# A change to a kernel

A Trainium2 kernel in raw Bass. Each change is traced through the code before it is run; then its result is given, and at the end why.

## The inputs

From the reference program:

~~~python
kernel_name = 'mk_seq_postln_d1_jaxref_r4_6d01df'
~~~

The reference program's inputs, by name, type and shape:

~~~text
L0_attn_x: float32 [16, 512, 256]
L0_attn_Wq: float32 [256, 256]
L0_attn_bq: float32 [256]
L0_attn_Wk: float32 [256, 256]
L0_attn_bk: float32 [256]
L0_attn_Wv: float32 [256, 256]
L0_attn_bv: float32 [256]
L0_attn_Wo: float32 [256, 256]
L0_attn_bo: float32 [256]
L0_ffn_wqkv: float32 [2, 256, 1536]
L0_ffn_q_scale: float32 [2, 64]
L0_ffn_k_scale: float32 [2, 64]
L0_ffn_wo: float32 [2, 512, 256]
L0_ffn_ln_g: float32 [2, 256]
L0_ffn_ln_b: float32 [2, 256]
L0_ffn_w1: float32 [2, 256, 1364]
L0_ffn_b1: float32 [2, 1364]
L0_ffn_w2: float32 [2, 682, 256]
L0_ffn_b2: float32 [2, 256]
~~~

## The kernel

This version passes the check below. Parts that the changes do not touch are left out, as marked.

~~~python
from contextlib import ExitStack
import numpy as np
import concourse.bass as bass
from concourse import mybir
F32 = mybir.dt.float32
F32R = mybir.dt.float32r
BF16 = mybir.dt.bfloat16
ACT = mybir.ActivationFunctionType
ALU = mybir.AluOpType
AX = mybir.AxisListType
P = 128
SEQS, SEQ, CH = 16, 512, 256
TILES = SEQ // P
CT = CH // P
# ... lines 15 to 19 left out
def need(engine, sem, value):
    if not (isinstance(value, int) and value <= 0):
        engine.wait_ge(sem, value)
# ... lines 23 to 26 left out
def head_attention(nc, ctx, x_in, w, x_out, consts, W0=None, raw=None):
    ident, identr, half = consts["ident"], consts["identr"], consts["minus_half"]
    ones_row, minus_identb = consts["ones_row"], consts["minus_identb"]
    def sb(name, shape, dtype=F32):
        return ctx.enter_context(nc.sbuf_tensor("a_" + name, shape, dtype))
    def sem(name):
        return ctx.enter_context(nc.semaphore("a_" + name))
# ... lines 34 to 48 left out
    oT = [sb(f"oT{i}", [P, CT, P]) for i in range(2)]
    resid = [sb(f"r{i}", [P, CH]) for i in range(2)]
    stats, carrier, mv = sb("stats", [P, 6]), sb("carrier", [P, 1]), [sb(f"mv{i}", [P, 2]) for i in range(2)]
    vareps, rstd = ([sb(f"{n}{i}", [P, 1]) for i in range(2)] for n in ("ve", "rs"))
# ... lines 53 to 79 left out
    s_oT = sem("oT")
# ... lines 81 to 111 left out
    def _(sp):
# ... lines 113 to 125 left out
        sp.dma_start(bo_row[:], w["bo"].unsqueeze(0)).then_inc(s_w, 16)
# ... lines 127 to 132 left out
        def one(n, par, r):
            for u in units_of(n):
                if u == X_AT and exists(n) and exists(n + 1):
                    need(sp, s_r, TILES * n)
# ... lines 137 to 151 left out
    def _(pool):
        def sum_heads(n, u):
            U = UNITS * n + u
            e = probs[u % NE]
            need(pool, s_zt, 2 * U)
# ... lines 157 to 159 left out
            need(pool, s_z, U - 3)
            nc.gpsimd.tensor_tensor(z4[u % 4][:], z8[:, 0:4], z8[:, 4:8], ALU.add).then_inc(s_zt, 1)
        def normalise(n, u):
            e = probs[u % NE][:, DVE_HEADS:]
            pool.wait_ge(s_zi, UNITS * n + u + 1)
            nc.gpsimd.tensor_tensor(e, e, zinv[u % 2][:].unsqueeze(1).to_broadcast([P, HEADS - DVE_HEADS, P]),
                                    ALU.mult).then_inc(s_pp, 1)
        def rstd_of(n, qt):
            m = TILES * n + qt
            pool.wait_ge(s_st, 3 * m + 3)
            need(pool, s_n, m - 1)
# ... lines 171 to 185 left out
    def _(act):
        def evacuate_xT(n):
            for ct in range(CT):
                act.wait_ge(s_pt, 8 * n + ct + 1)
                nc.scalar.activation(xT[:, ct], B[ct][:], ACT.Copy).then_inc(s_xT, 1)
# ... lines 191 to 200 left out
        for which in range(2):
            for ot, part in PART_ORDER:
                part_of_qk(0, CT * which + ot, part)
        def one(n, par, r):
            for u in units_of(n):
                if exists(n):
                    U = UNITS * n + u
                    need(act, s_av, U - NE + 1)
                    for b in range(4):
                        hs = slice(4 * b, 4 * b + 4)
# ... lines 211 to 213 left out
                if uu % TILES == TILES - 1 and exists(nn):
                    qt = uu // TILES
                    act.wait_ge(s_av, UNITS * nn + uu + 1)
                    need(act, s_Y, TILES * nn + qt - 1)
                    nc.scalar.activation(oT[qt % 2][:], O[:], ACT.Copy).then_inc(s_oT, 1)
# ... lines 219 to 225 left out
    def _(dve):
        def evacuate_v(n, par, j):
            need(dve, s_av, UNITS * (n - 1))
# ... lines 229 to 231 left out
            for e in range(2):
                last = nc.vector.tensor_tensor(
                    v_pad[par][:, 2 * j:2 * j + 2, :, 48 * e:48 * e + HDIM], src[:, :, :, e],
                    bias[:, :, e].unsqueeze(1).to_broadcast([P, 2, HEADS // 2, HDIM]), ALU.add)
# ... lines 236 to 240 left out
        def one(n, par, r):
            for u in units_of(n):
                if exists(n):
                    U = UNITS * n + u
                    dve.wait_ge(s_S, U + 1)
                    need(dve, s_sub, 4 * U - 4)
# ... lines 247 to 249 left out
                if exists(nn):
                    U = UNITS * nn + uu
                    dve.wait_ge(s_z, U + 1)
                    need(dve, s_pp, U - 1)
                    nc.vector.reciprocal(zinv[uu % 2][:], Z).then_inc(s_zi, 1)
                    dve.wait_ge(s_zi, U + 1)
                    e = probs[uu % NE][:, :DVE_HEADS]
                    nc.vector.tensor_tensor(e, e, zinv[uu % 2][:].unsqueeze(1).to_broadcast([P, DVE_HEADS, P]),
                                            ALU.mult).then_inc(s_p, 1)
                nn, back, uu = lagged(n, u, 7, UNITS)
                if uu % TILES == TILES - 1 and exists(nn):
# ... lines 261 to 263 left out
                    need(dve, s_out[qt % 2], 16 * (2 * nn + qt // 2))
                    nc.vector.tensor_scalar(normed[qt % 2][:], resid[qt % 2][:], mv[qt % 2][:, 0:1],
                                            rstd[qt % 2][:, 0:1], ALU.subtract, ALU.mult).then_inc(s_n, 1)
# ... lines 267 to 288 left out
    def _(pe):
        def piece_free(n, piece):
            if piece < 2:
                need(pe, s_vv, 2 * n - 1 + piece)
# ... lines 293 to 296 left out
        def transpose_x(n, par):
            for ct in range(CT):
                piece_free(n, ct)
                for t in range(TILES):
                    last = nc.tensor.transpose(B[ct][:, t * P:(t + 1) * P], x_tok[par][:, t, ct * P:(ct + 1) * P], ident[:])
                last.then_inc(s_pt, 1)
        def project_qk(n, i, k):
# ... lines 304 to 308 left out
            last = nc.tensor.matmul(B[ot][:], (wq, wk)[which][:, k, ot * P:(ot + 1) * P], xT[:, k],
                                    start=(k == 0), stop=(k == CT - 1), skip_group_check=True)
            if k == CT - 1:
                last.then_inc(s_pt, 1)
        def less_part(n, i, part):
            which, ot = divmod(i, CT)
            pe.wait_ge(s_part, part_count(n, i, part))
            nc.tensor.matmul(B[ot][:], minus_identb[:], parts[which][:, part, ot], start=False, stop=True,
                             skip_group_check=True).then_inc(s_less, 1)
        def project_v(n, tile, k):
# ... lines 319 to 321 left out
            last = nc.tensor.matmul(B[j][:, t * CH:(t + 1) * CH], xT[:, k, tile * P:(tile + 1) * P], wv[:, k],
                                    start=(k == 0), stop=(k == CT - 1), skip_group_check=True)
            if t == 1 and k == CT - 1:
                last.then_inc(s_pt, 1)
        def output(n, uu, k):
            qt = uu // TILES
            m = TILES * n + qt
            if k == 0:
                pe.wait_ge(s_oT, m + 1)
                need(pe, s_r, m)
                last_sum = UNITS * n + uu + 3
                pe.wait_ge(s_zi, min(last_sum, UNITS * SEQS) if isinstance(n, int) else last_sum)
                nc.tensor.matmul(Y, ones_row[0:1, :], bo_row[0:1, :], start=True, stop=False, skip_group_check=True)
            last = nc.tensor.matmul(Y, oT[qt % 2][:, k], wo[:, k], start=False, stop=(k == CT - 1),
                                    skip_group_check=True)
            if k == CT - 1:
                last.then_inc(s_Y, 1)
        def project(n, u, k):
            if exists(n) and exists(n + 1):
                for i, part in parts_at(u - 1):
                    if k == 0 and part < PARTS - 1:
                        less_part(n + 1, i, part)
                if u in QK_AT:
                    project_qk(n + 1, QK_AT.index(u), k)
                if u in V_AT:
                    project_v(n + 1, V_AT.index(u), k)
# ... lines 348 to 360 left out
        def one(n, par, r):
            for u in units_of(n):
                if exists(n):
# ... lines 364 to 368 left out
                    for h in range(HEADS):
                        if h % 4 == 0:
                            need(pe, s_exp, 4 * U - 3 + h // 4)
# ... lines 372 to 376 left out
                if exists(nn):
                    U = UNITS * nn + uu
                    pe.wait_ge(s_zt, 2 * U + 2)
                    need(pe, s_zi, U)
# ... lines 381 to 383 left out
                    for j in range(4):
                        last = nc.tensor.matmul(Z, ident[:], z4[uu % 4][:, j], start=(j == 0), stop=(j == 3),
                                                skip_group_check=True)
                    last.then_inc(s_z, 1)
                nn, back, uu = lagged(n, u, 3, UNITS)
                if exists(nn):
                    qt, kt = uu // TILES, uu % TILES
                    pn = par if not back else 1 - par
                    if kt == 0:
                        need(pe, s_oT, TILES * nn + qt)
# ... lines 394 to 396 left out
                    for t in range(CT):
                        if t == DVE_HEADS // JH:
                            pe.wait_ge(s_pp, UNITS * nn + uu + 1)
                        for e in range(2):
                            for g in range(4):
                                last = nc.tensor.matmul(
                                    O[32 * g:32 * g + 32, t], v_pad[pn][:, kt, 4 * t + g, 32 * e:32 * e + 32],
                                    probs[uu % NE][:, JH * t + 2 * g + e], start=(kt == 0 and t == 0 and e == 0),
                                    stop=(kt == TILES - 1 and e == 1 and t == 1), tile_position=(0, 32 * g),
                                    skip_group_check=True)
                    last.then_inc(s_av, 1)
                project(n, u, 0)
                if exists(n):
                    U = UNITS * n + u
                    pe.wait_ge(s_nm, U + 1)
                    for b in range(4):
                        last = nc.tensor.matmul(S[:, 4 * b:4 * b + 4], identr[:],
                                                negmax[u % 2][:].unsqueeze(1).to_broadcast([P, 4, P]),
                                                start=False, stop=True, skip_group_check=True)
                        last.then_inc(s_sub, 1)
                project(n, u, 1)
# ... lines 418 to 425 left out
def make_constants(nc, ctx):
    def sb(name, shape, dtype=F32):
        return ctx.enter_context(nc.sbuf_tensor("c_" + name, shape, dtype))
    c = {"ident": sb("ident", [P, P]), "identr": sb("identr", [P, P], F32R),
# ... lines 430 to 432 left out
    with nc.Block() as block:
        @block.gpsimd
        def _(pool):
            nc.gpsimd.memset(c["minus_half"][:], -0.5).then_inc(s_i, 1)
            nc.gpsimd.memset(c["ones_row"][:], 1.0).then_inc(s_i, 1)
            nc.gpsimd.memset(c["ident"][:], 0.0).then_inc(s_i, 1)
            pool.wait_ge(s_i, 3)
            nc.gpsimd.affine_select(out=c["ident"][:], in_=c["ident"][:], compare_op=ALU.not_equal, fill=1.0, base=0,
                                    pattern=[[-1, P]], channel_multiplier=1).then_inc(s_i, 1)
        @block.vector
        def _(dve):
            dve.wait_ge(s_i, 4)
            nc.vector.tensor_copy(c["identr"][:], c["ident"][:]).then_inc(s_i, 1)
            nc.vector.tensor_copy(c["identb"][:], c["ident"][:]).then_inc(s_i, 1)
            nc.vector.tensor_scalar(c["minus_identb"][:], c["ident"][:], -1.0, None, ALU.mult).then_inc(s_i, 1)
# ... lines 448 to 450 left out
LHEADS, LDIM = 8, 64
INNER = LHEADS * LDIM
HID = int(CH * 4 * 2 / 3)
CHUNKS = -(-HID // P)
HC = -(-HID // CHUNKS)
LAST = HID - (CHUNKS - 1) * HC
# ... lines 457 to 459 left out
PAIRS = INNER // P
IH = INNER // P
def layer_of(n):
    return n // SEQS
def load_layer(nc, ctx, tag):
    def sb(name, shape, dtype=F32):
        return ctx.enter_context(nc.sbuf_tensor(f"w{tag}_" + name, shape, dtype))
    return {"o": sb("o", [P, IH, CH]), "w2": sb("w2", [P, CHUNKS, CH]),
# ... lines 468 to 477 left out
        engine.dma_start(out, src).then_inc(sem, 16)
    load(dst["o"][:], w["wo2"][layer].rearrange("(k p) o -> p k o", p=P))
    load(dst["w2"][0:HC, 0:CHUNKS - 1], w["w2"][layer, 0:full].rearrange("(k p) o -> p k o", p=HC))
    load(dst["w2"][0:LAST, CHUNKS - 1], w["w2"][layer, full:HID])
    load(dst["w2"][LAST:LAST + 1, CHUNKS - 1], w["b2"][layer:layer + 1])
    load(dst["b1"][0:HC], w["b1"][layer])
    for name in ("ln_g", "ln_b"):
        load(dst[name][:], w[name][layer])
def layers(nc, ctx, x_a, x_b, y_out, w, W, raw, consts):
    ident, half, identb = consts["ident"], consts["minus_half"], consts["identb"]
    def sb(name, shape, dtype=F32):
        return ctx.enter_context(nc.sbuf_tensor("b_" + name, shape, dtype))
    def sem(name):
        return ctx.enter_context(nc.semaphore("b_" + name))
    def bank(name, shape=(P, 512)):
        return ctx.enter_context(nc.psum_tensor("b_" + name, list(shape), F32))
    x_tok = [sb(f"x{i}", [P, TILES, CH]) for i in range(2)]
    x2 = [sb(f"x2{i}", [P, TILES, CH]) for i in range(2)]
    base_tab = sb("base_tab", [P, TILES, 4, LDIM])
    tab = [sb("tab0", [P, TILES, 4, LDIM]), base_tab]
    srow = [sb(f"srow{i}", [P, 4, LDIM]) for i in range(LAYERS)]
    mask = [sb(f"mask{i}", [P, 2, P], BF16) for i in range(2)]
    zero_col = sb("zero_col", [P, 1])
    carrier = sb("carrier", [P, 1])
    HIGH, LOW = 0, 1
    wqkv = sb("wqkv", [P, 2, CT, 3 * INNER], F32R)
    w1 = sb("w1", [P, 2, CT, 2 * HID], F32R)
    hT0 = [sb(f"hT0{i}", [P, 2, P], F32R) for i in range(2)]
    hT1 = [sb(f"hT1{i}", [P, 2, P + 2], F32R) for i in range(2)]
    sq = sb("sq", [P, 2, LHEADS, LDIM])
    t1 = [sb(f"t1{i}", [P, LHEADS, LDIM]) for i in range(2)]
    t2 = [sb(f"t2{i}", [P, LHEADS, LDIM]) for i in range(2)]
    ss = sb("ss", [P, 2 * LHEADS])
    ssc = sb("ssc", [P, 2 * LHEADS])
    rn = [sb(f"rn{i}", [P, 2 * LHEADS]) for i in range(2)]
    qT = sb("qT", [P, 2, PAIRS, P], F32R)
    kT = sb("kT", [P, 2, PAIRS, 2, P], F32R)
    v = sb("v", [P, TILES, INNER])
    mx = sb("mx", [P, 4])
    nb = [sb(f"nb{i}", [P, 4]) for i in range(2)]
    probs = [sb(f"p{i}", [P, 4, 2 * P]) for i in range(2)]
# ... lines 519 to 525 stand in the diff
    mv, ve, rstd = ([sb(f"{n}{i}", [P, 2]) for i in range(2)] for n in ("mv", "ve", "rstd"))
    hn = sb("hn", [P, CH])
    hnT = sb("hnT", [P, 2, CT, SEQ], F32R)
    hnT32 = sb("hnT32", [P, CT, P])
    a_sb = [sb(f"a{i}", [P, CHUNKS, 2 * P]) for i in range(2)]
    g_sb = [sb(f"g{i}", [P, CHUNKS, 2 * P]) for i in range(2)]
    xo = [sb(f"xo{i}", [P, 2, CH]) for i in range(2)]
    x0 = [sb(f"x0{i}", [P, 2, CH]) for i in range(2)]
    fstats = sb("fstats", [P, 2, 6])
    fmv, fve, frstd = (sb(n, [P, 2, 2]) for n in ("fmv", "fve", "frstd"))
    y = x0
    X = [bank(f"X{i}") for i in range(3)]
    SB = bank("S", (P, 4, 2 * P))
    M = bank("M")
    F = [bank(f"F{i}", (P, 2, 2 * P)) for i in range(2)]
    s_w = sem("weights")
    s_c = sem("constants")
    s_tab = sem("tables")
    s_x = [sem(f"x_loaded{i}") for i in range(2)]
    s_x0 = [sem(f"x0_loaded{i}") for i in range(2)]
    s_hT = sem("hT")
    s_hTe = sem("hT_evacuated")
    s_hTl = sem("hT_low")
    s_hnl = sem("hnT_low")
    s_raw = sem("raw_weights")
    s_high, s_split = sem("weights_high"), sem("weights_split")
    s_q, s_k, s_v = sem("q"), sem("k"), sem("v")
    s_sq = sem("squares")
    s_ve = sem("v_evacuated")
    s_rot = sem("rot_products")
    s_ss = sem("sums_of_squares")
    s_qr = sem("q_rotated")
    s_ks = sem("k_sum")
    s_rn = sem("norms")
    s_kr = sem("k_rotated")
    s_qkT = sem("qkT")
    s_qkTe = sem("qkT_evacuated")
    s_qkTl = sem("qkT_low")
    s_S = sem("scores")
    s_mx = sem("row_max")
    s_nb = sem("exp_bias")
    s_pr = sem("probs")
    s_PT = sem("probs_transposed")
# ... lines 569 to 577 stand in the diff
    s_st = sem("ln_stats")
    s_rs = sem("ln_rstd")
    s_hn = sem("ln_normed")
    s_F = sem("F")
    s_Fg = sem("F_gate")
    s_Fa = sem("F_value")
    s_ge = sem("gelu")
    s_um = [sem("gated_first"), sem("gated_second")]
    s_w2 = sem("w2")
    s_xo = sem("xo")
    s_fs = sem("final_stats")
    s_fr = sem("final_rstd")
    s_y = sem("y")
    s_stored = [sem(f"stored{i}") for i in range(2)]
    WEIGHTS = 16 * (LAYER_LOADS + 1 + 8)
    block = ctx.enter_context(nc.Block())
    def split_weights(j):
        dst, cols = (wqkv, 3 * INNER) if SPLITS[j][0] == "wqkv" else (w1, 2 * HID)
        return raw[:, :, 0:cols], dst[:, HIGH], dst[:, LOW]
    def split_at(n, w_):
        return {(0, 2): 1, (SEQS - 1, 2): 2, (SEQS, 3): 3}.get((n, w_)) if isinstance(n, int) else None
# ... lines 599 to 603 left out
    def gated(engine, unit, n, w_, t):
# ... lines 605 to 607 left out
        cols = slice(t * P, (t + 1) * P)
        engine.wait_ge(s_ge, 2 * m + h + 1)
        engine.wait_ge(s_Fa, 3 * (TILES * m + 2 * h + 2))
        unit.tensor_tensor(a_sb[h][0:HC, 0:CHUNKS - 1, cols], a_sb[h][0:HC, 0:CHUNKS - 1, cols],
                           g_sb[h][0:HC, 0:CHUNKS - 1, cols], ALU.mult)
        unit.tensor_tensor(a_sb[h][0:LAST, CHUNKS - 1, cols], a_sb[h][0:LAST, CHUNKS - 1, cols],
                           g_sb[h][0:LAST, CHUNKS - 1, cols], ALU.mult).then_inc(s_um[t], 1)
    def tile_exists(t):
        return not isinstance(t, int) or 0 <= t < ALL_TILES
    def seq_exists(n):
        return not isinstance(n, int) or 0 <= n < ALL_SEQS
    def sequences(engine, one):
# ... lines 620 to 623 left out
        for layer, first, end in ((0, 4, SEQS - 2), (1, SEQS + 2, 2 * SEQS - 2)):
            with engine.Fori(0, (end - first) // 2) as i:
                for j in range(2):
                    one(2 * i + (first + j), j, i + first // 2, lambda d: layer)
# ... lines 628 to 632 left out
    def _(sp):
# ... lines 634 to 640 left out
        H = LDIM // 2
# ... lines 642 to 648 left out
        def one(n, par, r, layer):
            for w_ in range(TILES):
# ... lines 651 to 656 left out
                if tile_exists(T - 1):
# ... lines 658 to 675 left out
                if w_ == (2 if isinstance(n, int) and n == SEQS + 1 else 1) and seq_exists(n + 1) and seq_exists(n):
                    need(sp, s_x2, TILES * n)
# ... lines 678 to 680 left out
                    load_x(n + 1, 1 - par, None, layer(1))
                if w_ % 2 == 1:
                    h, d, m = output_half(n, w_)
                    if seq_exists(m) and layer(-d) == LAYERS - 1:
                        sp.wait_ge(s_stored[h], 16 * m)
                        sp.dma_start(x0[h][:], x_a[bass.ts(m - SEQS, 1), h * 2 * P:(h + 1) * 2 * P, :]
                                     .rearrange("a (t p) c -> p (a t) c", p=P)).then_inc(s_x0[h], 16)
                if isinstance(n, int) and n == ALL_SEQS + 1 and w_ == 2:
                    break
        sequences(sp, one)
        for h in range(2):
            sp.wait_ge(s_stored[h], 16 * ALL_SEQS)
    @block.gpsimd
    def _(pool):
        def rotate(t):
            pool.wait_ge(s_rot, 2 * t + 1)
            nc.gpsimd.tensor_tensor(t1[0][:], t1[0][:], t2[0][:], ALU.add).then_inc(s_qr, 1)
            pool.wait_ge(s_rot, 2 * t + 2)
            nc.gpsimd.tensor_tensor(t1[1][:], t1[1][:], t2[1][:], ALU.add).then_inc(s_ks, 1)
        def norms(t, p):
            pool.wait_ge(s_ss, 2 * t + 2)
            need(pool, s_pr, 2 * t - 2)
            nc.gpsimd.tensor_tensor(rn[p][:], ssc[:], half[:], ALU.pow).then_inc(s_rn, 1)
        nc.gpsimd.memset(zero_col[:], 0.0).then_inc(s_c, 1)
        for i in range(2):
            nc.gpsimd.memset(hT1[i][:].bitcast(F32), 0.0).then_inc(s_c, 1)
            nc.gpsimd.memset(a_sb[i][:], 1.0).then_inc(s_c, 1)
            nc.gpsimd.memset(mask[i][:], 0.0).then_inc(s_c, 1)
        nc.gpsimd.memset(hs[:], 0.0).then_inc(s_c, 1)
        pool.wait_ge(s_c, 8)
        for i in range(2):
            nc.gpsimd.affine_select(out=mask[i][:, i], in_=mask[i][:, i], compare_op=ALU.is_ge, fill=MASKED, base=0,
                                    pattern=[[-1, P]], channel_multiplier=1).then_inc(s_c, 1)
            nc.gpsimd.affine_select(out=mask[i][:, 1 - i], in_=mask[i][:, 1 - i], compare_op=ALU.is_ge, fill=MASKED,
                                    base=0, pattern=[[1, P]], channel_multiplier=-1).then_inc(s_c, 1)
        rotate(0)
        norms(0, 0)
        def one(n, par, r, layer):
            for w_ in range(TILES):
                T = TILES * n + w_
                if tile_exists(T - 2):
                    slot = (w_ - 2) % TILES
                    cols = slice(slot * P, (slot + 1) * P)
                    pool.wait_ge(s_hTe, T + 2)
                    nc.gpsimd.tensor_tensor(hnT[:, LOW, :, cols], hnT32[:], hnT[:, HIGH, :, cols], ALU.subtract
                                            ).then_inc(s_hnl, 1)
                if tile_exists(T + 1):
                    rotate(T + 1)
                if tile_exists(T + 1):
                    norms(T + 1, (w_ + 1) % 2)
                if w_ % 2 == 0:
                    h, d, m = finished_half(n, w_)
                    if seq_exists(m) and layer(-d) == LAYERS - 1:
                        j = 2 * (m - SEQS) + h
                        pool.wait_ge(s_fs, 6 * j + 6)
                        nc.gpsimd.tensor_tensor(frstd[:, :, 0], fve[:, :, 0], half[:, 0:2], ALU.pow).then_inc(s_fr, 1)
                if tile_exists(T - 1):
                    p = (w_ + 1) % 2
                    pool.wait_ge(s_st, 4 * (T - 1) + 4)
                    need(pool, s_hn, T - 2)
                    nc.gpsimd.tensor_tensor(rstd[p][:, 0:1], ve[p][:, 0:1], half[:, 0:1], ALU.pow).then_inc(s_rs, 1)
                if w_ % 2 == 0:
                    gated(pool, nc.gpsimd, n, w_, 1)
# ... lines 744 to 747 left out
    def _(act):
        def evacuate_hT(T, n, w_, layer):
            act.wait_ge(s_hT, T + 2)
            if tile_exists(T + 1):
                p = (w_ + 1) % 2
                nc.scalar.activation(hT0[p][:, HIGH], X[2][:, 0:P], ACT.Copy)
                nc.scalar.activation(hT1[p][:, HIGH, 1:P + 1], X[2][:, P:2 * P], ACT.Copy)
                last_col = zero_col[:] if (w_ + 1) % TILES == TILES - 1 else X[2][:, 2 * P - 1:2 * P]
                last = nc.scalar.activation(hT1[1 - p][:, HIGH, 0:1], last_col, ACT.Copy)
            if tile_exists(T - 2):
                n2, w2_ = back(n, w_, 2)
                W2 = W[layer(0 if w_ >= 2 else -1)]
                need(act, s_hnl, T - 2)
# ... lines 761 to 765 left out
        def squares(t):
            act.wait_ge(s_q, t + 1)
            need(act, s_ss, 2 * t - 1)
            nc.scalar.activation(sq[:, 0], X[0][:], ACT.Square).then_inc(s_sq, 1)
            act.wait_ge(s_k, t + 1)
            nc.scalar.activation(sq[:, 1], X[1][:], ACT.Square).then_inc(s_sq, 1)
        def evacuate_v(t, w_):
            act.wait_ge(s_v, t + 1)
            need(act, s_AV, t - 2)
            nc.scalar.activation(v[:, w_], X[2][:], ACT.Copy).then_inc(s_ve, 1)
        def gate(T, i, w_, layer):
            c = 3 * (w_ % 2) + i
            rows = HC if c < CHUNKS - 1 else LAST
            act.wait_ge(s_F, 3 * (T - TILES) + i + 1)
            nc.scalar.activation(g_sb[w_ // 2][0:rows, c], F[i % 2][0:rows, 1], ACT.Identity,
                                 bias=W[layer(-1)]["b1"][0:rows, 1, c:c + 1]).then_inc(s_Fg, 1)
        def split_high(j):
            need(act, s_raw, 16 * j)
            if j == 2:
                act.wait_ge(s_v, TILES * SEQS)
            if j == 3:
                act.wait_ge(s_F, 3 * TILES * SEQS)
            src, high, _ = split_weights(j)
            nc.scalar.activation(high, src, ACT.Copy).then_inc(s_high, 1)
        split_high(0)
        act.wait_ge(s_w, WEIGHTS)
        act.wait_ge(s_c, 12)
        evacuate_hT(-1, -1, 3, lambda d: 0)
        squares(0)
        evacuate_v(0, 0)
        def one(n, par, r, layer):
            for w_ in range(TILES):
                T = TILES * n + w_
                p = w_ % 2
                live, feed = tile_exists(T), seq_exists(n - 1)
                if live:
                    act.wait_ge(s_qkT, 2 * T + 1)
                    nc.scalar.activation(qT[:, HIGH], X[0][:].rearrange("p (b q) -> p b q", q=P), ACT.Copy).then_inc(s_qkTe, 1)
                    act.wait_ge(s_qkT, 2 * T + 2)
                    nc.scalar.activation(kT[:, HIGH, :, p], X[1][:].rearrange("p (b q) -> p b q", q=P), ACT.Copy
                                         ).then_inc(s_qkTe, 1)
                if feed:
                    gate(T, 0, w_, layer)
# ... lines 809 to 816 stand in the diff
                    squares(T + 1)
                if live:
                    act.wait_ge(s_PT, 2 * T + 1)
                    evacuate_PT(w_, 0)
                if w_ % 2 == 0:
                    h, d = (1, 2) if w_ == 0 else (0, 1)
                    m = n - d
                    if seq_exists(m):
                        act.wait_ge(s_Fg, 3 * (TILES * m + 2 * h + 2))
                        nc.scalar.activation(g_sb[h][0:HC, 0:CHUNKS - 1], g_sb[h][0:HC, 0:CHUNKS - 1], ACT.Gelu)
                        nc.scalar.activation(g_sb[h][0:LAST, CHUNKS - 1], g_sb[h][0:LAST, CHUNKS - 1], ACT.Gelu
                                             ).then_inc(s_ge, 1)
                if feed:
                    gate(T, 1, w_, layer)
                if live:
                    exps(T, w_, 1)
                if tile_exists(T + 1):
                    evacuate_v(T + 1, (w_ + 1) % TILES)
                if feed:
                    gate(T, 2, w_, layer)
                if live:
# ... lines 838 to 843 left out
        def keys(w_):
            return slice(0, P) if w_ == 0 else slice(0, 2 * P)
        def exps(T, w_, hf):
            act.wait_ge(s_nb, 2 * T + hf + 1)
            for e in range(2):
                for ps in range(2):
                    i, h = 2 * e + ps, 4 * hf + 2 * ps + e
                    last = nc.scalar.activation(probs[hf][:, i, keys(w_)], SB[:, i, keys(w_)], ACT.Exp,
                                                bias=nb[hf][:, i:i + 1], scale=rn[w_ % 2][:, h:h + 1],
                                                accum_out=rs[w_ % 2][:, h:h + 1])
            last.then_inc(s_pr, 1)
        def evacuate_PT(w_, hf):
            nc.scalar.activation(PT[hf][:, :, keys(w_)], SB[:, :, keys(w_)], ACT.Copy).then_inc(s_PTe, 1)
        sequences(act, one)
    @block.vector
    def _(dve):
        def rot_products(t, w_, layer):
            for i in range(2):
                dve.wait_ge(s_sq, 2 * t + i + 1)
                need(dve, s_qkT, 2 * t - 1 + i)
                src = X[i][:].rearrange("p (h d) -> p h d", d=LDIM)
                rows = tab[layer][:, w_]
                cos = rows[:, 2 * i].unsqueeze(1).to_broadcast([P, LHEADS, LDIM])
                sin = rows[:, 2 * i + 1].unsqueeze(1).to_broadcast([P, LHEADS, LDIM])
                H = LDIM // 2
                nc.vector.tensor_tensor(t1[i][:], src, cos, ALU.mult)
                nc.vector.tensor_tensor(t2[i][:, :, 0:H], src[:, :, H:LDIM], sin[:, :, 0:H], ALU.mult)
                nc.vector.tensor_tensor(t2[i][:, :, H:LDIM], src[:, :, 0:H], sin[:, :, H:LDIM], ALU.mult
                                        ).then_inc(s_rot, 1)
            nc.vector.tensor_reduce(out=ss[:].rearrange("p (a h) -> p a h", a=2), in_=sq[:], axis=AX.X, op=ALU.add
                                    ).then_inc(s_ss, 1)
            dve.wait_ge(s_ss, 2 * t + 1)
            need(dve, s_rn, t)
            nc.vector.tensor_scalar(ssc[:], ss[:], 1e-24, None, ALU.max).then_inc(s_ss, 1)
        def scale_k(t, p):
            dve.wait_ge(s_rn, t + 1)
            nc.vector.tensor_tensor(t1[1][:], t1[1][:], rn[p][:, LHEADS:2 * LHEADS].unsqueeze(2)
                                    .to_broadcast([P, LHEADS, LDIM]), ALU.mult).then_inc(s_kr, 1)
# ... lines 882 to 886 left out
        def row_max(T, w_, hf):
            cols = slice(0, P) if w_ == 0 else slice(0, 2 * P)
            dve.wait_ge(s_S, 2 * T + hf + 1)
            nc.vector.tensor_reduce(out=mx[:], in_=SB[:, :, cols], axis=AX.X, op=ALU.max).then_inc(s_mx, 1)
            dve.wait_ge(s_mx, 2 * T + hf + 1)
            nc.vector.scalar_tensor_tensor(
                out=nb[hf][:].rearrange("p (e s) -> p e s", e=2), in0=mx[:].rearrange("p (e s) -> p e s", e=2),
                scalar=-1.0, in1=rn[w_ % 2][:, 4 * hf:4 * hf + 4].rearrange("p (s e) -> p e s", e=2),
                op0=ALU.mult, op1=ALU.mult).then_inc(s_nb, 1)
        def value(T, i, w_, layer):
            c = 3 * (w_ % 2) + i
            rows = HC if c < CHUNKS - 1 else LAST
            dve.wait_ge(s_Fg, 3 * (T - TILES) + i + 1)
            nc.vector.tensor_scalar(a_sb[w_ // 2][0:rows, c], F[i % 2][0:rows, 0],
                                    W[layer(-1)]["b1"][0:rows, 0, c:c + 1], None, ALU.add).then_inc(s_Fa, 1)
        def split_low(j):
            dve.wait_ge(s_high, j + 1)
            src, high, low = split_weights(j)
            nc.vector.tensor_tensor(low, src, high, ALU.subtract).then_inc(s_split, 1)
        def low_hT(T, w_):
            p = (w_ + 1) % 2
            dve.wait_ge(s_hTe, T + 2)
            nc.vector.tensor_tensor(hT0[p][:, LOW], X[2][:, 0:P], hT0[p][:, HIGH], ALU.subtract)
            nc.vector.tensor_tensor(hT1[p][:, LOW, 1:P + 1], X[2][:, P:2 * P], hT1[p][:, HIGH, 1:P + 1], ALU.subtract)
            last_col = zero_col[:] if (w_ + 1) % TILES == TILES - 1 else X[2][:, 2 * P - 1:2 * P]
            nc.vector.tensor_tensor(hT1[1 - p][:, LOW, 0:1], last_col, hT1[1 - p][:, HIGH, 0:1], ALU.subtract
                                    ).then_inc(s_hTl, 1)
        dve.wait_ge(s_c, 12)
        split_low(0)
        low_hT(-1, 3)
        dve.wait_ge(s_w, WEIGHTS)
        for layer in range(LAYERS):
            need(dve, s_tab, TILES * layer)
            for t in range(TILES):
                nc.vector.tensor_tensor(tab[layer][:, t], base_tab[:, t], srow[layer][:], ALU.mult).then_inc(s_tab, 1)
        dve.wait_ge(s_tab, LAYERS * TILES)
        rot_products(0, 0, 0)
        scale_k(0, 0)
        def one(n, par, r, layer):
            for w_ in range(TILES):
                T = TILES * n + w_
                p = w_ % 2
                live, feed = tile_exists(T), seq_exists(n - 1)
                if tile_exists(T - 2):
                    n2, w2_ = back(n, w_, 2)
                    p2 = par if w_ >= 2 else 1 - par
                    dve.wait_ge(s_rs, T - 1)
                    need(dve, s_hT, T + 1)
                    nc.vector.tensor_scalar(hn[:, 0:P], x2[p2][:, w2_, 0:P], mv[p][:, 0:1], rstd[p][:, 0:1],
                                            ALU.subtract, ALU.mult)
                    nc.vector.tensor_scalar(hn[:, P:CH], hs[:, w2_], mv[p][:, 0:1], rstd[p][:, 0:1],
                                            ALU.subtract, ALU.mult).then_inc(s_hn, 1)
                if live:
                    low_qkT(T, 0, p)
                if live:
                    low_qkT(T, 1, p)
# ... lines 943 to 959 stand in the diff
                    dve.wait_ge(s_wo, T)
                    nc.vector.tensor_tensor(x2[p1][:, w1_], M[:, 0:CH], x_tok[p1][:, w1_], ALU.add).then_inc(s_x2, 1)
                if finished(n, w_, layer):
                    final_stats(*finished(n, w_, layer))
                if tile_exists(T + 1):
                    rot_products(T + 1, (w_ + 1) % TILES, layer(0 if w_ < 3 else 1))
                if feed:
                    value(T, 1, w_, layer)
                if live:
                    row_max(T, w_, 1)
                if w_ % 2 == 0:
                    gated(dve, nc.vector, n, w_, 0)
                if feed:
                    value(T, 2, w_, layer)
                if tile_exists(T + 1):
                    scale_k(T + 1, 1 - p)
                if finished(n, w_, layer):
                    final_norm(*finished(n, w_, layer))
                if tile_exists(T - 1):
                    q = 1 - p
                    n1_count = n1 + 1
# ... lines 981 to 1018 left out
        def final_norm(m, h):
            j = 2 * (m - SEQS) + h
            dve.wait_ge(s_fr, j + 1)
            for t in range(2):
                last = nc.vector.tensor_scalar(y[h][:, t], xo[h][:, t], fmv[:, t, 0:1], frstd[:, t, 0:1],
                                               ALU.subtract, ALU.mult)
# ... lines 1025 to 1027 left out
    def _(pe):
        PART_PAIRS = [(HIGH, HIGH), (HIGH, LOW), (LOW, HIGH)]
        def keys(w_):
            return slice(0, P) if w_ == 0 else slice(0, 2 * P)
        def transpose_h(T, n, w_, par):
            need(pe, s_ve, min(T + 1, ALL_TILES) if isinstance(T, int) else T + 1)
            if not (isinstance(T, int) and T < 0):
                pe.wait_ge(s_hTe, T + 1)
            if tile_exists(T + 1):
# ... lines 1037 to 1040 left out
                for ct in range(CT):
                    last = nc.tensor.transpose(X[2][:, ct * P:(ct + 1) * P], x_tok[pn][:, wn, ct * P:(ct + 1) * P], ident[:])
            if tile_exists(T - 2):
                pe.wait_ge(s_hn, T - 1)
                for ct in range(CT):
                    last = nc.tensor.transpose(X[2][:, (2 + ct) * P:(3 + ct) * P], hn[:, ct * P:(ct + 1) * P], ident[:])
# ... lines 1047 to 1050 left out
        def projection_ready(t, layer):
# ... lines 1052 to 1054 left out
            need(pe, s_qkTl, 2 * t)
        def project(i, signal):
            for k in range(CT):
                for a, b in PART_PAIRS:
                    last = nc.tensor.matmul(X[i][:], hT_of(k, a), wqkv[:, b, k, i * INNER:(i + 1) * INNER],
                                            start=(k == 0 and (a, b) == PART_PAIRS[0]),
                                            stop=(k == CT - 1 and (a, b) == PART_PAIRS[-1]))
            last.then_inc(signal, 1)
# ... lines 1063 to 1066 left out
        def scores(T, w_, hf):
            need(pe, s_PTe, 2 * T + hf)
            cols = keys(w_)
            m = mask[w_ % 2][:].rearrange("p a q -> p (a q)")[:, cols]
            for e in range(2):
                nc.tensor.matmul(SB[:, 2 * e:2 * e + 2, cols], identb[:],
                                 m.unsqueeze(1).to_broadcast([P, 2, cols.stop]), start=True, stop=False,
                                 skip_group_check=True)
            if hf == 0:
                pe.wait_ge(s_qkTl, 2 * T + 2)
            for ps in range(2):
                for e in range(2):
                    rows = slice(64 * e, 64 * e + 64)
                    for a, b in PART_PAIRS:
                        last = nc.tensor.matmul(SB[:, 2 * e + ps, cols], qT[rows, a, 2 * hf + ps],
                                                kT[rows, b, 2 * hf + ps].rearrange("p a q -> p (a q)")[:, cols],
                                                start=False, stop=True, skip_group_check=True)
            last.then_inc(s_S, 1)
        def transpose_probs(T, w_, hf):
            pe.wait_ge(s_pr, 2 * T + hf + 1)
            for i in range(4):
                for a in range(1 if w_ == 0 else 2):
                    last = nc.tensor.transpose(SB[:, i, a * P:(a + 1) * P], probs[hf][:, i, a * P:(a + 1) * P], ident[:])
            last.then_inc(s_PT, 1)
# ... lines 1091 to 1104 stand in the diff
            f = 3 * (T - TILES) + i
            c, hf = 3 * (w_ % 2) + i, w_ // 2
            if i == 0:
                if w_ % 2 == 0:
                    pe.wait_ge(s_hnl, T - 2)
                if isinstance(T, int) and T % (TILES * SEQS) == TILES:
                    pe.wait_ge(s_split, SPLITS.index(("w1", layer(-1))) + 1)
                need(pe, s_Fa, f)
            elif i == 1:
                need(pe, s_Fa, f - 2)
                need(pe, s_xo, T - 6)
            else:
                pe.wait_ge(s_Fa, f - 1)
            size = HC if c < CHUNKS - 1 else LAST
            for part in range(2):
                for k in range(CT):
                    col = part * HID + c * HC
                    for a, b in PART_PAIRS:
                        last = nc.tensor.matmul(F[i % 2][0:size, part], w1[:, a, k, col:col + size],
                                                hnT[:, b, k, hf * 2 * P:(hf + 1) * 2 * P],
                                                start=(k == 0 and (a, b) == PART_PAIRS[0]),
                                                stop=(k == CT - 1 and (a, b) == PART_PAIRS[-1]))
            last.then_inc(s_F, 1)
        pe.wait_ge(s_w, WEIGHTS)
        pe.wait_ge(s_c, 12)
        tile_parity["next"] = 0
        transpose_h(-1, -1, 3, 1)
        projection_ready(0, 0)
        project(0, s_q)
        project(1, s_k)
        project(2, s_v)
        def one(n, par, r, layer):
            for w_ in range(TILES):
                T = TILES * n + w_
                live, feed = tile_exists(T), seq_exists(n - 1)
                counts["next"] = 16 * (r + 1 + par)
                tile_parity["next"] = (w_ + 1) % 2
                if live:
                    pe.wait_ge(s_qr, T + 1)
                    for b in range(PAIRS):
                        last = nc.tensor.transpose(X[0][:, b * P:(b + 1) * P], t1[0][:, 2 * b:2 * b + 2].rearrange("p h d -> p (h d)"), ident[:])
                    last.then_inc(s_qkT, 1)
                    pe.wait_ge(s_kr, T + 1)
                    for b in range(PAIRS):
                        last = nc.tensor.transpose(X[1][:, b * P:(b + 1) * P], t1[1][:, 2 * b:2 * b + 2].rearrange("p h d -> p (h d)"), ident[:])
                    last.then_inc(s_qkT, 1)
                if feed:
                    hidden(T, 0, w_, layer)
                if tile_exists(T + 1) or tile_exists(T - 2):
                    transpose_h(T, n, w_, par)
                if tile_exists(T - 1):
                    n1, w1_ = back(n, w_, 1)
                    times_v(T - 1, w1_, 1)
# ... lines 1158 to 1178 stand in the diff
                    hidden(T, 1, w_, layer)
                if live:
                    scores(T, w_, 1)
                    need(pe, s_x2, T)
                    pe.wait_ge(s_ve, T + 1)
                    times_v(T, w_, 0)
                if tile_exists(T + 1):
                    project(2, s_v)
                if feed:
                    hidden(T, 2, w_, layer)
                h, d, m = output_half(n, w_)
                if seq_exists(m):
                    t = w_ % 2
                    pe.wait_ge(s_um[t], 2 * m + h + 1)
                    if feed:
                        pe.wait_ge(s_Fa, 3 * (T - TILES) + 2)
                    else:
                        pe.wait_ge(s_xo, T - 6)
                    for c in range(CHUNKS):
                        rows = HC if c < CHUNKS - 1 else LAST + 1
                        last = nc.tensor.matmul(F[1][:, t], a_sb[h][0:rows, c, t * P:(t + 1) * P],
                                                W[layer(-d)]["w2"][0:rows, c], start=(c == 0), stop=(c == CHUNKS - 1))
# ... lines 1201 to 1206 left out
def rotary_tables():
    d = np.arange(0, LDIM, 2, dtype=np.float32)
    t = np.arange(SEQ, dtype=np.float32)
    freqs = t[:, None] * (np.float32(1.0) / np.float32(10000.0) ** (d / np.float32(LDIM)))[None, :]
    base = (d + np.float32(0.4 * LDIM)) / np.float32(1.4 * LDIM)
# ... lines 1212 to 1217 left out
def build(nc, w, y_out):
    x_a = nc.dram_tensor("x_after_heads", (SEQS, SEQ, CH), F32).ap()
    x_b = nc.dram_tensor("x_after_layer", (SEQS, SEQ, CH), F32).ap()
    with ExitStack() as ctx:
        consts = make_constants(nc, ctx)
        W0 = load_layer(nc, ctx, 0)
        raw = ctx.enter_context(nc.sbuf_tensor("raw_weights", [P, CT, 3 * INNER], F32))
# ... lines 1225 to 1229 left out
def kernel(**inputs):
# ... lines 1231 to 1238 left out
    def swapped(a):
        return np.concatenate([a[..., LDIM // 2:], a[..., :LDIM // 2]], axis=-1)
# ... lines 1241 to 1260 left out
~~~

## The check

Each version is built for the chip and then run in the instruction-level simulator with its race detector on. The run must end, and the outputs must be finite and agree with the reference within bounds. A version can fail by a data race, a semaphore race, a deadlock, NaN or inf, wrong values, a read of memory that it has not written, or a refusal by the build. The simulator fills memory that was never written with NaN and refuses most reads of bytes that still belong to an earlier tile.

## Change 1, to the kernel above

~~~diff
--- before.py
+++ after.py
@@ -519,7 +519,7 @@
     rs = [sb(f"rs{i}", [P, LHEADS]) for i in range(2)]
     rinv = sb("rinv", [P, LHEADS])
     PT = [sb(f"PT{i}", [P, 4, 2 * P]) for i in range(2)]
-    o_n = sb("o_n", [P, INNER])
+    oU = sb("oU", [P, IH, P])
     oT = sb("oT", [P, IH, P])
     hs = sb("hs", [P, TILES, P])
     stats = sb("stats", [P, 2, 6])
@@ -569,9 +569,9 @@
     s_PTe = sem("PT_evacuated")
     s_AV = sem("av")
     s_ri = sem("row_sums_inverted")
-    s_on = sem("o_normalised")
-    s_oT = sem("oT")
-    s_oTe = sem("oT_evacuated")
+    s_oU = sem("oU_evacuated")
+    s_R = sem("inverse_sums_spread")
+    s_oTn = sem("oT_normalised")
     s_wo = sem("o_projected")
     s_x2 = sem("x2")
     s_sh = [sem(f"shifted{i}") for i in range(TILES)]
@@ -809,8 +809,8 @@
                 if tile_exists(T + 1) or tile_exists(T - 2):
                     evacuate_hT(T, n, w_, layer)
                 if tile_exists(T - 1):
-                    act.wait_ge(s_oT, T)
-                    nc.scalar.activation(oT[:], M[:], ACT.Copy).then_inc(s_oTe, 1)
+                    act.wait_ge(s_AV, T)
+                    nc.scalar.activation(oU[:], M[:].rearrange("p (b q) -> p b q", q=P), ACT.Copy).then_inc(s_oU, 1)
                 if live:
                     exps(T, w_, 0)
                 if tile_exists(T + 1):
@@ -943,17 +943,16 @@
                 if feed:
                     value(T, 0, w_, layer)
                 if tile_exists(T - 1):
-                    dve.wait_ge(s_AV, T)
+                    dve.wait_ge(s_pr, 2 * T)
                     nc.vector.reciprocal(rinv[:], rs[1 - p][:]).then_inc(s_ri, 1)
-                    dve.wait_ge(s_ri, T)
-                    nc.vector.tensor_tensor(o_n[:].rearrange("p (h d) -> p h d", d=LDIM),
-                                            M[:].rearrange("p (h d) -> p h d", d=LDIM),
-                                            rinv[:].unsqueeze(2).to_broadcast([P, LHEADS, LDIM]), ALU.mult
-                                            ).then_inc(s_on, 1)
                 if tile_exists(T + 1):
                     low_hT(T, w_)
                 if live:
                     row_max(T, w_, 0)
+                if tile_exists(T - 1):
+                    dve.wait_ge(s_R, T)
+                    nc.vector.tensor_tensor(oT[:], M[:].rearrange("p (b q) -> p b q", q=P), oU[:], ALU.mult
+                                            ).then_inc(s_oTn, 1)
                 if tile_exists(T - 1):
                     n1, w1_ = back(n, w_, 1)
                     p1 = par if w_ >= 1 else 1 - par
@@ -1091,14 +1090,16 @@
         def times_v(t, w_, hf):
             pe.wait_ge(s_PTe, 2 * t + hf + 1)
             slots = 1 if w_ == 0 else 2
-            for e in range(2):
-                for ps in range(2):
-                    i, h = 2 * e + ps, 4 * hf + 2 * ps + e
-                    for a in range(slots):
-                        first = hf == 0 and i == 0 and a == 0
-                        last = nc.tensor.matmul(M[:, h * LDIM:(h + 1) * LDIM], PT[hf][:, i, a * P:(a + 1) * P],
-                                                v[:, w_ if a == w_ % 2 else w_ - 1, h * LDIM:(h + 1) * LDIM], start=first,
-                                                stop=(hf == 1 and i == 3 and a == slots - 1), skip_group_check=True)
+            for ps in range(2):
+                b = 2 * hf + ps
+                for a in range(slots):
+                    for e in range(2):
+                        rows, h = slice(64 * e, 64 * e + 64), 2 * b + e
+                        last = nc.tensor.matmul(M[rows, b * P:(b + 1) * P],
+                                                v[:, w_ if a == w_ % 2 else w_ - 1, h * LDIM:(h + 1) * LDIM],
+                                                PT[hf][:, 2 * e + ps, a * P:(a + 1) * P],
+                                                start=(b == 0 and a == 0), stop=(b == IH - 1 and a == slots - 1),
+                                                tile_position=(0, 64 * e), skip_group_check=True)
             if hf == 1:
                 last.then_inc(s_AV, 1)
         def hidden(T, i, w_, layer):
@@ -1158,21 +1159,22 @@
                 if live:
                     scores(T, w_, 0)
                 if tile_exists(T - 1):
-                    pe.wait_ge(s_on, T)
+                    pe.wait_ge(s_ri, T)
+                    pe.wait_ge(s_oU, T)
                     for b in range(IH):
-                        last = nc.tensor.transpose(M[:, b * P:(b + 1) * P], o_n[:, b * P:(b + 1) * P], ident[:])
-                    last.then_inc(s_oT, 1)
+                        spread = rinv[:, 2 * b:2 * b + 2].unsqueeze(2).to_broadcast([P, 2, LDIM])
+                        last = nc.tensor.transpose(M[:, b * P:(b + 1) * P], spread, ident[:])
+                    last.then_inc(s_R, 1)
                 if tile_exists(T + 1):
                     projection_ready(T + 1, layer(0 if w_ < 3 else 1))
                     project(0, s_q)
+                    project(1, s_k)
                 if tile_exists(T - 1):
-                    pe.wait_ge(s_oTe, T)
+                    pe.wait_ge(s_oTn, T)
                     wo = W[layer(0 if w_ >= 1 else -1)]["o"]
                     for b in range(IH):
                         last = nc.tensor.matmul(M[:, 0:CH], oT[:, b], wo[:, b], start=(b == 0), stop=(b == IH - 1))
                     last.then_inc(s_wo, 1)
-                if tile_exists(T + 1):
-                    project(1, s_k)
                 if live:
                     transpose_probs(T, w_, 0)
                 if feed:
~~~

### Trace

1. The diff, hunk by hunk.
- SBUF: `o_n [P, INNER]` is replaced by `oU [P, IH, P]`. Both are 512 fp32, 2048 bytes per partition, so there is no growth.
- Semaphores: `s_on`, `s_oT`, `s_oTe` go; `s_oU`, `s_R`, `s_oTn` come.
- ACT: waits `s_AV >= T` and copies bank M to `oU`.
- DVE: `reciprocal` to `rinv` now waits on `s_pr >= 2*T`. The normalising product moves after `row_max(T, w_, 0)`, reads M and `oU`, and writes `oT`.
- PE `times_v`: v is now stationary and `PT` moving. The output is `M[64e:64e+64, b*P:(b+1)*P]`.
- PE main: `rinv` spread by transposes into M, `project(1, s_k)` earlier, output projection behind `s_oTn`.

2. Do `times_v` shapes and heads agree? Stationary `v[:, slot, h*64:(h+1)*64]` is K=128, M=64. Moving `PT[hf][:, 2*e+ps, a*P:...]` is K=128 keys by 128 queries. The output is 64 partitions by 128 columns, which fits. For hf=1, ps=0, e=1: b=2, h=5; the old formula gave 4+0+1=5 with i=2, and the new PT index is 2. These agree. The four b cover 512 columns and two e cover 128 partitions, so all of M is written before it is read. Both operands are fp32 SBUF tensors, and `tile_position=(0, 64 * e)` matches the output's start partition.

3. Do the start flags lose a partial sum? `start=(b == 0 and a == 0)` holds for e=0 and e=1, at hf=0, ps=0. The Trainium skill's PSUM page says a first matmul clears bits over the bank times the quadrants written. So e=0 clears quadrants 0-1 and e=1 clears quadrants 2-3. Both come before any a=1 matmul, because e is the inner loop. Even a clear over all partitions would hit no group still to accumulate, other than e=0's b=0, a=0 result. That result does accumulate at a=1, so a whole-bank clear over all partitions would matter; the quadrant rule rules it out.
For b=1..3 at a=0 the bits are clear, so the matmul overwrites; a=1 then adds. At w_=0 only a=0 runs. At hf=1 no start occurs (b is 2 or 3), and columns 256-511 still have clear bits since nothing else writes M between `times_v(T, w_, 0)` and the next window's `times_v(T - 1, w1_, 1)`. This closes.

4. Does the algebra give the old `oT`? `oU[64e+d, b, q]` is the unnormalised output of head 2b+e. `spread` is `rinv[q, 2b+e]` repeated over 64 d, and its transpose puts `rinv[q, 2b+e]` at partition 64e+d, column q. The product is the normalised output in the layout the old transpose gave, with `wo[:, b]` unchanged.

5. Bank M through window T=5, for tile 4.
- PE `times_v(4, ., 1)` raises `s_AV` to 5.
- ACT waits 5, reads M, raises `s_oU` to 5.
- PE waits `s_ri >= 5` and `s_oU >= 5`, writes the transposes, raises `s_R` to 5.
- DVE waits `s_R >= 5`, reads M, raises `s_oTn` to 5.
- PE waits that, overwrites `M[:, 0:CH]`, raises `s_wo`.
- DVE reads M for x2 after `dve.wait_ge(s_wo, T)`; PE waits `need(pe, s_x2, T)` before `times_v(5, ., 0)`.
Every change of engine has a semaphore on the producing instruction, so there is neither a race nor a bank collision.

6. Is `rinv` read by PE while DVE rewrites it? The next reciprocal is in window 6, and DVE waited `s_R >= 5` in window 5, after the last transpose. Ordered. Is `rs[1 - p]` complete? Tile 4's second `exps` raises `s_pr` to 10 = 2*5. It is rewritten by `exps(6, ., 0)`, which needs `s_nb` from a `row_max` that follows the reciprocal and the `s_R` wait, whose PE side waited on `s_ri`. Ordered.

7. `oU`: DVE reads it after `s_R`, which PE raises only after `s_oU`, so the write is ordered transitively. ACT's next write needs `s_AV >= 6`, which needs `times_v(5, ., 1)`, behind `s_x2`, behind the DVE product. `oT`: the PE reader finishes at `s_wo >= 5`, waited on by DVE before window 6. Same-engine DVE hazards: the product reads neither `rinv` nor anything DVE has just written. The removed `s_ri` wait on DVE protected a read that is gone.

8. Does the new order close a cycle? DVE's `s_R` wait stands behind `low_hT` (needs `s_hTe`, from ACT before its `s_AV` wait) and `row_max(T, w_, 0)` (needs `s_S`; PE issues `scores(T, w_, 0)` before the transposes). PE's `s_ri` wait needs the reciprocal, before both, which needs `s_pr >= 2T` from the previous ACT window. PE's `s_oU` wait needs ACT past `evacuate_hT` and `s_AV`, both fed by earlier PE work. ACT issues `oU` before `exps(T, w_, 0)`, so it does not depend on `row_max`. No cycle.

9. Is `project(1, s_k)` safe earlier? It overwrites X[1], read by `low_qkT(T, 1, p)`. `need(pe, s_qkTl, 2 * t)` with t=T+1 asks for 2T+2, the count `scores` treats as both halves of tile T. It runs in the `project(0)` block, ahead of both. Closed.

10. Ends of the loop. T=0: `tile_exists(-1)` is false on all three engines. T=ALL_TILES: `live` is false, but all counts that the changed waits ask for (`s_pr` 2T, `s_AV` T, `s_ri` T, `s_oU` T, `s_R` T, `s_oTn` T) come from tile T-1. Each new semaphore rises once per tile, so the symbolic windows keep the same formula.

11. Operand legality. The DVE product has one PSUM input and one SBUF input, both at partition 0. The transpose input is a stride-0 3-D pattern `[P, 2, LDIM]`, 128 elements, with dim 0 as the partitions. Other printed transposes pass 2-D views. The Trainium skill puts partitions in dim 0 and lets later dims be element steps, and its fast-weight-load range of column steps includes 0, so hardware permits it. Whether the builder checks the rank is not printed.

12. The riskiest access is the PE read of `rinv` through the broadcast and its overwrite of M. `pe.wait_ge(s_ri, T)` and `pe.wait_ge(s_oU, T)` close its ordering. The remaining doubt is a builder check on the 3-D transpose input. Numbers, flags and orders all close, so the forecast is a pass.

Verdict before the run: it passes the check (chance of passing: 82 in 100).

### Result

The version was refused by the build.

~~~text
AssertionError: matmul: the stationary operand (lhsT) lowers to [[8, 128], [1, 2], [0, 64]], which must be a [K, M] pattern with exactly one free dimension (got 3 dims including the partition dim); slice or rearrange lhsT so its free dims merge (the compiler back end: "RHS AP can only have one free dimension")
  line 1208, in _: sequences(pe, one)
  line 623, in sequences: peeled(n)
  line 621, in peeled: one(n, n % 2, n // 2, lambda d: (n + d) // SEQS)
  line 1166, in one: last = nc.tensor.transpose(M[:, b * P:(b + 1) * P], spread, ident[:])
~~~

## Trying a fix

The build refuses the stationary operand of the new spreading transpose. `rinv` is `[P, 8]`; `rinv[:, 2 * b:2 * b + 2].unsqueeze(2).to_broadcast([P, 2, LDIM])` gives partition step 8 over 128, then step 1 over 2 heads and step 0 over 64 copies, the printed `[[8, 128], [1, 2], [0, 64]]`. Those free dims cannot merge. Step 12 left this as a doubt only. A repair must present one head at a time, with free pattern `[0, 64]`, and place its 64 result rows at `64 * e`. A matmul against `ident` computes the same transpose and takes the `tile_position` already used in `times_v`. Materialising the spread could cost another vector write. In `times_v`, each `v` slice has one free run of 64, so the slip is not repeated there.

~~~diff
--- before.py
+++ after.py
@@ -1163,6 +1163,9 @@
                     pe.wait_ge(s_oU, T)
                     for b in range(IH):
-                        spread = rinv[:, 2 * b:2 * b + 2].unsqueeze(2).to_broadcast([P, 2, LDIM])
-                        last = nc.tensor.transpose(M[:, b * P:(b + 1) * P], spread, ident[:])
+                        for e in range(2):
+                            spread = rinv[:, 2 * b + e:2 * b + e + 1].to_broadcast([P, LDIM])
+                            last = nc.tensor.matmul(M[64 * e:64 * e + 64, b * P:(b + 1) * P], spread, ident[:],
+                                                    start=True, stop=True, tile_position=(0, 64 * e),
+                                                    skip_group_check=True)
                     last.then_inc(s_R, 1)
                 if tile_exists(T + 1):
~~~

Each stationary operand now has a single free dimension, and eight matmuls fill all 128 partitions and 512 columns of `M`. Each starts and stops its own result, so cleared written bits lose no later sum. The last one still raises `s_R` once. Remaining risks are a builder objection to a stride of 0 in the stationary operand, and an unseen fault in the rewritten `times_v`, which the build had not fully passed. The orders recount cleanly, so a pass is likely. Chance of passing: 80 in 100.

The patched version passed the check.

The run confirms that the builder takes a stride-0 stationary operand with one free dimension, and that the numbers and orders pass; the patched version was not run on a chip. The patch cures the fault and keeps the change and its waits, with eight matmuls for four transposes. "A repair must present one head at a time" is too strong: copies of the spread written to SBUF first, which the same paragraph weighs, can also give one free dimension.

## Why change 1 failed

Outside the DoubleRow modes, the builder accepts as `lhsT` only a [K, M] pattern whose free dimensions merge into one; the message states this rule for the operand here. A transpose is a matmul, `out = in.T @ identity`, so its input is the stationary operand. Two free dimensions, each with a count above 1, merge only if the outer step equals the inner count times the inner step. Before the change the input was `o_n[:, b * P:(b + 1) * P]`, a single run of step 1.

On a chip. The build refuses this version, so no program exists and nothing reaches a chip.

The trace in hindsight. Step 11 went wrong. It had the right operand and wrote its pattern as `[P, 2, LDIM]`, then reasoned "so hardware permits it" from the range of column steps for fast weight load. That range describes one column step, and for non-fp32 weights, while `rinv` is fp32. This operand needs two steps, 1 and 0. The stride of 0 was not the obstacle: the patched version keeps it, alone, and passes.

The step never set down that the transpose's input is the stationary operand, and never tried to merge the dimensions. The passing code pointed the same way: q and k are flattened with `.rearrange("p h d -> p (h d)")` before their transposes, while the broadcasts of `negmax` and `m.unsqueeze(1)` are moving operands. That is evidence of the limit; the message states it. Step 12 named the doubt but still forecast a pass.

Step 3 holds: it names the one partial sum that a wider clear would hit, and the clear covers only the quadrants written. The trace named no second fault, and the run of the patched version showed none.

To carry over. When a broadcast or multi-dimensional view becomes the input of a TensorE transpose or the `lhsT` of a matmul, write out its [step, count] pairs and check that all free dimensions merge into one. A stride-0 repeat inside a step-1 dimension does not merge.
